# A change to a kernel

A Trainium2 kernel in raw Bass. Each change is traced through the code before it is run; then its result is given, and at the end why.

## The inputs

From the reference program:

~~~python
kernel_name = 'mk_adj_preln_d4_adj_r2_604ab9'
~~~

The reference program's inputs, by name, type and shape:

~~~text
x: float32 [4096, 128]
adj: float32 [4096, 4096]
L0_gnn_W: float32 [128, 128]
L0_gnn_b: float32 [128]
L0_gnn_gamma: float32 [128]
L0_gnn_beta: float32 [128]
L1_gnn_W: float32 [128, 128]
L1_gnn_b: float32 [128]
L2_gnn_W: float32 [128, 128]
L2_gnn_B: float32 [128]
L2_gnn_mu: float32 [1]
L2_gnn_sigma: float32 [1]
L3_gnn_weight: float32 [128, 128]
L3_gnn_bias: float32 [128]
~~~

## The kernel

This version passes the check below. Parts that the changes do not touch are left out, as marked.

~~~python
import concourse.bass as bass
from concourse import mybir
from contextlib import ExitStack
P = 128
N = 4096
PANEL = 512
NP = N // PANEL
B = PANEL // P
NBLK = N // P
TILE_SLOTS = 9
S_SLOTS = 3
KEEP_AT, USE_AT = (0, 2, 3, 5), (-8, -6, -5, -4)
ONES_AHEAD = 2
KEPT_LOAD_AHEAD = 9
Y_SLOTS = 2
MAIN_BANKS, CHAIN_BANKS, SMALL_BANKS = 3, 2, 3
ROW_SUMS_BANK = ("main", 1)
IN, L0, L1A, L1B, L2, L3 = "input", 0, 1, 2, 3, 4
LN_EPS = 1e-5
BN_EPS = 1e-5
DEG_EPS = 1e-6
TINY = 1e-18
CUTOFF = 0.5
LAST_ROW_AFTER = (L0, 0, 4)
X_PAIR_BEHIND_VISIT = {NP - 1: 1, 2 * NP - 1: 2, 4 * NP - 1: 3}
FIRST_ROW = ("norm 0 norm 1", "scale 0 transpose 0", "scale 1 support 0", "transpose 1 support 1", "", "", "", "")
INPUT_ORDERS = {0: ("norm",), 4: ("scale", "transpose"), 5: ("support",)}
LN_SLOTS = 8
KEPT = ("x..x..x.",
        "x...x...",
        "xxx.x...",
        "xxx..x..",
        ".x.x.xx.",
        "xx...xxx",
        "x..xx..x",
        "x..x...x")
HOLD = 7
def kept_in_dram(i, j):
    return KEPT[i][j] == "x"
def early_layer0(i, j):
    return j == i + 1 and i < 3
STAGES = {
    IN: [(0, "norm"), (0, "scale"), (0, "transpose"), (0, "support")],
    "batch_norm": [(0, "bn_apply"), (2, "untranspose"), (2, "norm"), (3, "scale")],
    L1A: [(2, "dense")],
    L1B: [(1, "dense"), (2, "norm"), (4, "transpose"), (6, "support")],
    L2: [(1, "untranspose"), (2, "norm")],
    L3: [(2, "dense")],
}
MAKES = {("batch_norm", "scale"): (L1A, 2), (L1A, "dense"): (L1B, 2),
         (L1B, "support"): (L2, 2), (L2, "norm"): (L3, 1)}
def sweeps():
    up = range(NP)
    fresh_last = lambda i, rest: [*range(i - 1), *rest, *range(max(i - 1, 0), i)]
    rows = [(i, j, False, j <= i or early_layer0(i, j)) for i in up
            for j in ([0] if i == 1 else []) + fresh_last(i, range(NP - 1, i, -1))[:7 if i != 1 else 6] + [i]]
    l0 = [(i, j, True, False) for i in up for j in range(i + 1, NP) if not early_layer0(i, j)]
    l1a = [(i, j, True, False) for j in up for i in (0, 1)] + [(1, 0, False, True)]
    l1a += [(i, j, True, j < i) for i in range(2, NP) for j in fresh_last(i, range(i, NP))]
    turn = [(1, 1), (2, 2), (0, 0), (1, 0), (2, 1), (2, 0)]
    turn += [(i, j) for i in range(3, NP) for j in fresh_last(i, [i])]
# ... lines 62 to 65 left out
class Step:
    def __init__(self, kind, layer=None, i=0, j=0, visit=None, k=None, e=None, bank=None, bank_uses=0, bank_free=None,
                 first=False, last=False, operand=None, products=0, ready=None, stages=None,
                 norm=None, ev=None, ev_free=0, rows=None, rows_free=0, ht=None, ht_free=0, ht_e=None,
                 support=None, diag_free=0, chain_count=0, main_count=0, n=None):
        self.kind, self.layer = kind, layer
        self.i, self.j, self.visit = i, j, visit
        self.k = k
        self.e, self.bank, self.bank_uses = e, bank, bank_uses
        self.bank_free = bank_free
        self.first, self.last = first, last
        self.operand, self.ready = operand, ready
        self.products, self.stages = products, stages
# ... lines 79 to 86 left out
class Planner:
    def __init__(self):
        self.steps, self.visits = [], []
        self.tick = 0
        self.count = dict.fromkeys(["product", "main", "chain", "small", "norm", "first_norms", "result", "biased"], 0)
        self.readers = {"ev": [], "rows": [], "ht": []}
        self.open = []
        self.late = []
        self.made_by, self.due, self.made = {}, {}, {}
        self.silu_norms = []
        self.row_adds, self.row_visit = 0, None
        self.groups, self.bank_user = {}, {}
        self.size = {}
    def emit(self, kind, **fields):
        self.steps.append(Step(kind, **fields))
        return self.steps[-1]
    def small(self, kind, **fields):
        e = self.count["small"]
        self.count["small"] += 1
        return self.emit(kind, e=e, bank=e % SMALL_BANKS, bank_uses=e // SMALL_BANKS, **fields)
    def take(self, buffer):
        readers = self.readers[buffer]
        readers.append(None)
        n = len(readers) - 1
        return {buffer: n, buffer + "_free": readers[n - 2] + 1 if n >= 2 else 0}
    def stage(self, panel):
        _, what = panel.stages.pop(0)
        layer, i = panel.layer, panel.i
        if what == "dense":
# ... lines 116 to 122 left out
            if layer == L1B:
                panel.biased = s.biased
                panel.silu = s.silu = len(self.silu_norms)
                s.silu_free = self.silu_norms[s.silu - 2] + 1 if s.silu >= 2 else 0
                self.silu_norms.append(None)
            if layer == L3:
# ... lines 129 to 137 left out
        elif what == "norm":
            s = self.emit("norm", layer=layer, i=i, norm=self.count["norm"], rows=None, e=None)
            self.count["norm"] += 1
            if layer == L1B:
                half = self.take("rows")
                panel.rows, s.rows, s.rows_free = half["rows"], half["rows"], half["rows_free"]
            if layer in ("batch_norm", L2):
                s.e = panel.e
# ... lines 146 to 150 left out
        elif what == "scale":
# ... lines 152 to 154 left out
            if layer == IN:
                half = self.take("rows")
                panel.rows, s.rows, s.rows_free = half["rows"], half["rows"], half["rows_free"]
            made_by = ("norm", panel.norm)
        elif what == "transpose":
# ... lines 160 to 172 left out
    def begin(self, layer, i, start, **fields):
        panel = Step("panel", layer=layer, i=i, stages=[(start + d, w) for d, w in STAGES[layer]], **fields)
        self.open.append(panel)
        return panel
    def first_sweep(self, rows):
        inputs = [Step("panel", layer=IN, i=i, stages=list(STAGES[IN])) for i in range(NP)]
        visit_of = {}
        def run(orders):
            words = orders.split()
            while words:
                what, i = words.pop(0), int(words.pop(0))
                if what == "product":
                    j = int(words.pop(0))
                    self.product(visit_of[i, j], L0, i, j, "chain")
                elif what == "degree_row":
                    self.made["degree_row", i] = self.small("degree_row", i=i).e
                else:
                    assert inputs[i].stages[0][1] == what, (what, i)
                    self.stage(inputs[i])
        for i in range(NP):
            if i == 0:
                orders = FIRST_ROW
            else:
                todo = [f"product {i} 0", f"product {i - 1} {i - 1}"][::1 if i > 1 else -1]
                todo += [f"product {i - 2} {i - 1}"] if i >= 2 and early_layer0(i - 2, i - 1) else []
                todo += [f"product {i} {j}" for j in range(1, i)]
                todo.insert(3, f"degree_row {i - 1}")
                orders, given = [], 0
                for n in range(NP):
                    upto = -(-(n + 1) * len(todo) // NP) if n < NP - 1 else len(todo)
                    upto = upto if n >= NP - 2 else min(upto, len(todo) - 1)
                    inputs_now = [f"{what} {i + 1}" for what in INPUT_ORDERS.get(n, ()) if i + 1 < NP]
                    orders.append(" ".join(todo[given:upto] + inputs_now))
# ... lines 206 to 222 left out
    def run_due(self):
        for panel in self.open:
            while panel.stages and panel.stages[0][0] <= self.tick:
                self.stage(panel)
        self.open = [p for p in self.open if p.stages]
        ready = [t for t in self.late if self.due.get((t[1], t[3]), 1 << 30) <= self.tick]
        kept = [t for t in self.late if t[0] <= len(self.visits) - (HOLD)]
        if kept or ready:
            for t in ready + [t for t in kept if t not in ready]:
                self.late.remove(t)
                self.product(*t, "chain")
            self.run_due()
    def take_until(self, made, what):
        while what not in made:
            self.stage(next(panel for panel in self.open if panel.stages))
    def need(self, layer, j):
        self.take_until(self.made_by, (layer, j))
# ... lines 240 to 252 left out
        last = g.products == self.size[key]
# ... lines 254 to 279 left out
    def radial_steps(self):
# ... lines 281 to 284 left out
        seeds, masks, freed, before = [], [], [], 0
# ... lines 286 to 288 left out
        def place(k, order, step):
            at.setdefault(k, []).append((order, step))
        for n, s in enumerate(keeps + uses):
# ... lines 292 to 295 left out
            if keep or not kept_in_dram(s.i, s.j):
# ... lines 297 to 306 left out
                counts["cleared"] += s.i == s.j
                ready = ("masked", counts["masked"], counts["cleared"] if s.i == s.j else 0)
                for kind, k, order in (("radial_seed", seed, n), ("radial_newton", newton, n + 0.1),
                                       ("radial_exp", exp, n + 1.4), ("radial_mask", mask, n + 1.5)):
# ... lines 311 to 313 left out
                if keep:
                    slot_stores[slot] += 1
                    step = Step("radial_store", **fields)
                    step.ready = ready
                    place(mask + 1, n + 1.7, step)
                    stored[s.i, s.j] = (slot, slot_stores[slot])
                    freed.append((mask + 1, ("stored", slot, slot_stores[slot])))
            else:
                slot_loads[slot] += 1
                before = max(before, s.k - KEPT_LOAD_AHEAD)
                step = Step("radial_load", **fields)
                step.free, step.stored = free[1], stored[s.i, s.j]
                place(before, n, step)
                ready = ("loaded", slot, slot_loads[slot])
            if not keep:
                s.n, s.ready = n, ready
                freed.append((s.k, ("used", s.k + 1)))
        for n, s in enumerate(s for s in products if s.layer == L3 and s.i == s.j):
            s.ones = n + 1
            place(s.k - ONES_AHEAD, -1, Step("add_ones", visit=s.visit, i=s.i, j=s.j))
# ... lines 334 to 340 left out
    def tile_loads(self):
        first, last = {}, {}
        for v in self.visits:
            v.k = v.radial = v.added = 0
        for t, s in enumerate(self.steps):
            uses_tile = s.kind in ("row_add", "radial_seed", "radial_newton", "radial_mask", "add_ones") or s.kind == "product" and s.layer != L2
            if not uses_tile:
                continue
            v = self.visits[s.visit]
            if s.kind == "product":
                v.k = s.k + 1
            elif s.kind == "row_add":
                v.added = s.adds + (s.n == 0)
                if s.n == 1:
                    last[s.before] = max(last[s.before], t)
            elif s.kind == "radial_mask":
                v.radial = s.ready[1]
            first.setdefault(s.visit, t)
            last[s.visit] = t
        loads, at = {}, -1
        in_slot, turns = [None] * (TILE_SLOTS + 1), [0] * (TILE_SLOTS + 1)
        for v, visit in enumerate(self.visits):
            if v not in first:
                continue
            slots = range(TILE_SLOTS + (v < self.layer0_visits))
            slot = min(slots, key=lambda n: -1 if in_slot[n] is None else last[in_slot[n]])
            visit.slot, visit.before = slot, in_slot[slot]
            turns[slot] += 1
            visit.turn = turns[slot]
            if visit.before is not None:
                at = max(at, last[visit.before])
                assert at < first[v], ("a tile is kept too long", v)
            in_slot[slot] = v
            loads.setdefault(at, []).append(v)
        steps = [Step("load", visit=v) for v in loads.get(-1, [])]
# ... lines 376 to 379 left out
    def run(self):
# ... lines 381 to 385 left out
        for n, (main, chain, tiles) in enumerate(all_sweeps):
# ... lines 387 to 391 left out
            if main == L1A:
                self.made["bias3"] = self.small("batch_norm").e
                for i in range(NP):
                    self.begin("batch_norm", i, self.tick + i)
                while (L1A, 0) not in self.made_by:
                    self.run_due()
                    self.tick += 1
            self.run_due()
            for i, j, m, ch in tiles:
# ... lines 401 to 409 left out
                if ch:
                    if self.due.get((chain, j), 1 << 30) <= self.tick:
                        self.product(v, chain, i, j, "chain")
                    else:
                        self.late.append((v, chain, i, j))
                self.run_due()
# ... lines 416 to 421 left out
def graph_layers_kernel(nc, x_in, adj_in, w0, b0, gamma, beta, w1, b1, w2, b2, mu, sigma, w3, b3, out):
    fp32, bf16 = mybir.dt.float32, mybir.dt.bfloat16
    ACT = mybir.ActivationFunctionType
    ALU = mybir.AluOpType
    steps, visits = Planner().run()
    with ExitStack() as ctx:
        def sb(name, shape):
            return ctx.enter_context(nc.sbuf_tensor(name, shape, fp32))
        def sem(name):
            return ctx.enter_context(nc.semaphore(name))
        kept = nc.dram_tensor("kept_weights", [NP, NP, P, B, PANEL], fp32, kind="Internal").ap()
# ... lines 433 to 450 left out
        bias3_in = sb("bias3_in", [1, P])
        col_vec = sb("col_vec", [P, 2])
        radial_in = sb("radial_in", [1, 2])
        radial = sb("radial", [P, 5])
        ident = sb("ident", [P, P])
        ones = sb("ones", [P, P])
        bias3 = sb("bias3", [P, P])
        tiny = sb("tiny", [P, 1])
        minus_half = sb("minus_half", [P, NBLK])
        row_sum = sb("row_sum", [P, NBLK])
        deg_in = sb("deg_in", [P, NBLK])
        d0 = sb("d0", [P, NBLK])
        deg3_in = sb("deg3_in", [P, 2, NBLK])
        d3 = sb("d3", [P, NBLK])
        ln_stats = sb("ln_stats", [P, B, 6])
        ln_mv = sb("ln_mv", [P, B, 2])
        ln_var = sb("ln_var", [P, LN_SLOTS, B])
        ln_negmean = sb("ln_negmean", [P, LN_SLOTS, B])
        ln_rstd = sb("ln_rstd", [P, LN_SLOTS, B])
        ln_scale = sb("ln_scale", [P, B])
        ln_shift = sb("ln_shift", [P, LN_SLOTS, B])
        bn_stats = sb("bn_stats", [P, NP, 6])
        bn_mv = sb("bn_mv", [P, 2])
        bn_var = sb("bn_var", [P, 1])
        bn_rstd = sb("bn_rstd", [P, 1])
        bn_affine = sb("bn_affine", [P, 3])
        def psum(name):
            return ctx.enter_context(nc.psum_tensor(name, [P, PANEL], fp32))
        banks = {("main", b): psum(f"main_{b}") for b in range(MAIN_BANKS)}
        banks.update({("chain", b): psum(f"chain_{b}") for b in range(CHAIN_BANKS)})
        small = [psum(f"small_{b}") for b in range(SMALL_BANKS)]
        row_sums = banks[ROW_SUMS_BANK][:, 0:NBLK]
        def by_block(ap):
            return ap.rearrange("p (b n) -> p b n", b=B)
        tile_loaded = [sem(f"tile_loaded_{s}") for s in range(TILE_SLOTS + 1)]
        x_loaded = [sem(f"x_loaded_{n}") for n in range(NP // 2)]
        first_consts_loaded = sem("first_consts_loaded")
        consts_loaded = sem("consts_loaded")
        zeroed = sem("zeroed")
        consts_made = sem("consts_made")
        ones_added = sem("ones_added")
        support0_biased = sem("support0_biased")
        activated = sem("activated")
        products_done = sem("products_done")
        small_done = sem("small_done")
        small_taken = [sem(f"small_taken_{b}") for b in range(SMALL_BANKS)]
        main_taken = sem("main_taken")
        chain_taken = sem("chain_taken")
        rows_added = sem("rows_added")
        folds_done = sem("folds_done")
        sums_read = sem("sums_read")
        blocks_added = sem("blocks_added")
        layer0_out = sem("layer0_out")
        bn_applied = sem("bn_applied")
        normed = sem("normed")
        variance_ready = sem("variance_ready")
        rstd_ready = sem("rstd_ready")
        shift_ready = sem("shift_ready")
        degree_ready = sem("degree_ready")
        operand0_ready = sem("operand0_ready")
        diag_ready = sem("diag_ready")
        degree3_in_ready = sem("degree3_in_ready")
        degree3_raw = sem("degree3_raw")
        bn_variance_ready = sem("bn_variance_ready")
        bn_rstd_ready = sem("bn_rstd_ready")
        bn_affine_ready = sem("bn_affine_ready")
        radial_ready = sem("radial_ready")
        recip_seeded = sem("recip_seeded")
        recip_done = sem("recip_done")
        exp_done = sem("exp_done")
        weights_masked = sem("weights_masked")
        diagonal_cleared = sem("diagonal_cleared")
        weights_stored = [sem(f"weights_stored_{s}") for s in range(S_SLOTS)]
# ... lines 524 to 527 left out
        def on_all(v):
            return v.rearrange("(a n) -> a n", a=1).broadcast_to([P, P])
# ... lines 530 to 535 left out
        CONSTS_LOADED = 16 * len(consts)
        CONSTS_MADE = 4
        def wait_loaded(engine, v):
            engine.wait_ge(tile_loaded[visits[v].slot], 16 * visits[v].turn)
        def tile_of(v):
            slot = visits[v].slot
            return tiles[:, slot, :, :] if slot < TILE_SLOTS else weights[:, S_SLOTS - 1, :, :]
        def wait_taken(engine, e):
            engine.wait_ge(small_taken[e % SMALL_BANKS], e // SMALL_BANKS + 1)
        def wait_slot_free(engine, free):
            if free is None:
                return
            if free[0] == "stored":
                engine.wait_ge(weights_stored[free[1]], 16 * free[2])
            else:
                engine.wait_ge(products_done, free[1])
        def wait_weights(engine, ready):
            if ready[0] == "loaded":
                engine.wait_ge(weights_loaded[ready[1]], 16 * ready[2])
            else:
                engine.wait_ge(weights_masked, ready[1])
                if ready[2]:
                    engine.wait_ge(diagonal_cleared, ready[2])
        block = ctx.enter_context(nc.Block())
        @block.sync
        def _(sp):
            def load_x(pair):
                pair_blocks = slice(2 * B * pair, 2 * B * pair + 2 * B)
                sp.dma_start(x[:, pair_blocks, :], x_in[:, pair_blocks, :]).then_inc(x_loaded[pair], 16)
            load_x(0)
            for s in steps:
                if s.kind == "load":
                    v = visits[s.visit]
                    if v.before is not None:
                        old = visits[v.before]
                        if old.k:
                            sp.wait_ge(products_done, old.k)
                        if old.added:
                            sp.wait_ge(rows_added, old.added)
                        if old.radial:
                            sp.wait_ge(weights_masked, old.radial)
                    sp.dma_start(tile_of(s.visit), adj_in[v.i, v.j, :, :, :]).then_inc(tile_loaded[v.slot], 16)
                    if s.visit in X_PAIR_BEHIND_VISIT:
                        load_x(X_PAIR_BEHIND_VISIT[s.visit])
                elif s.kind == "radial_load":
                    sp.wait_ge(weights_stored[s.stored[0]], 16 * s.stored[1])
                    wait_slot_free(sp, s.free)
                    sp.dma_start(weights[:, s.n % S_SLOTS, :, :], kept[s.i, s.j, :, :, :])\
                        .then_inc(weights_loaded[s.n % S_SLOTS], 16)
        @block.gpsimd
        def _(pool):
            nc.gpsimd.memset(ident[:, :], 0.0).then_inc(zeroed, 1)
            nc.gpsimd.memset(ones[:, :], 1.0).then_inc(consts_made, 1)
            nc.gpsimd.memset(tiny[:, :], TINY).then_inc(consts_made, 1)
            nc.gpsimd.memset(minus_half[:, :], -0.5).then_inc(consts_made, 1)
            pool.wait_ge(zeroed, 1)
            nc.gpsimd.affine_select(out=ident[:, :], in_=ident[:, :], compare_op=ALU.not_equal, fill=1.0, base=0,
                                    pattern=[[-1, P]], channel_multiplier=1).then_inc(consts_made, 1)
            pool.wait_ge(consts_made, CONSTS_MADE)
            pool.wait_ge(first_consts_loaded, 32)
            for s in steps:
                if s.kind == "support" and s.layer == IN:
                    wait_taken(pool, s.e)
                    support = support0[:, B * s.i:B * s.i + B, :]
                    nc.gpsimd.tensor_tensor(support, support, bias_rows[:, 2, :].unsqueeze(1).broadcast_to([P, B, P]), ALU.add)\
                        .then_inc(support0_biased, 1)
                elif s.kind == "norm":
                    h = s.norm % LN_SLOTS
                    pool.wait_ge(variance_ready, s.norm + 1)
                    nc.gpsimd.tensor_tensor(ln_rstd[:, h, :], ln_var[:, h, :], minus_half[:, 0:B], ALU.pow)\
                        .then_inc(rstd_ready, 1)
                    if s.layer in (IN, "batch_norm"):
                        pool.wait_ge(rstd_ready, s.norm + 1)
                        nc.gpsimd.tensor_tensor(ln_shift[:, h, :], ln_negmean[:, h, :], ln_rstd[:, h, :], ALU.mult)\
                            .then_inc(shift_ready, 1)
                elif s.kind == "degrees":
                    blocks = slice(B * s.i, B * s.i + B)
                    pool.wait_ge(sums_read, s.i + 1)
                    nc.gpsimd.tensor_tensor(d0[:, blocks], deg_in[:, blocks], minus_half[:, 0:B], ALU.pow)\
# ... lines 615 to 619 left out
                elif s.kind == "batch_norm":
                    pool.wait_ge(bn_variance_ready, 1)
                    nc.gpsimd.tensor_tensor(bn_rstd[:, :], bn_var[:, :], minus_half[:, 0:1], ALU.pow)\
                        .then_inc(bn_rstd_ready, 1)
                elif s.kind == "radial_mask" and s.i == s.j:
                    pool.wait_ge(weights_masked, s.ready[1])
                    w = weights[:, s.n % S_SLOTS, :, :]
# ... lines 627 to 630 left out
        def _(act):
            order = [0]
            def then(ins):
                order[0] += 1
                ins.then_inc(act_order, 1)
                act.wait_ge(act_order, order[0])
# ... lines 637 to 642 left out
            for s in steps:
                if s.kind in ("transpose", "degree_row") or s.kind == "support" and s.layer == IN:
                    act.wait_ge(small_done, s.e + 1)
                blocks = slice(B * s.i, B * s.i + B)
                if s.kind == "chain_evacuate":
                    act.wait_ge(products_done, s.k + 1)
# ... lines 649 to 652 left out
                elif s.kind == "transpose":
                    if s.ht_free:
                        act.wait_ge(small_done, s.ht_free)
                    nc.scalar.activation(rows_t[:, s.ht % 2, :], small[s.bank][:, :], ACT.Copy)\
                        .then_inc(small_taken[s.bank], 1)
                elif s.kind == "support" and s.layer == IN:
                    nc.scalar.activation(support0[:, blocks, :], by_block(small[s.bank][:, :]), ACT.Copy)\
                        .then_inc(small_taken[s.bank], 1)
# ... lines 661 to 678 left out
                elif s.kind == "scale":
                    h = s.norm % LN_SLOTS
                    act.wait_ge(shift_ready, s.first_norms + 1)
                    if s.layer == IN and s.rows_free:
                        act.wait_ge(small_done, s.rows_free)
                    for b in range(B):
                        to = rows[:, s.rows % 2, b, :] if s.layer == IN else operand_of[L1A][:, B * s.i + b, :]
                        last = nc.scalar.activation(to, x[:, B * s.i + b, :], ACT.Relu, scale=ln_rstd[:, h, b:b + 1],
                                                    bias=ln_shift[:, h, b:b + 1])
                    last.then_inc(normed, 1)
                elif s.kind == "bn_apply":
# ... lines 690 to 692 left out
                    nc.scalar.activation(sums_t[:, s.ev % 2, :], partial[:, s.i, :], ACT.Relu,
                                         scale=bn_affine[:, 0:1], bias=bn_affine[:, 2:3]).then_inc(bn_applied, 1)
                elif s.kind == "dense" and s.layer == L1A:
                    silu_table = True
                    wait_taken(act, s.e)
                    to = operand_of[L1B][:, blocks, :]
                    nc.scalar.activation(to, to, ACT.Silu).then_inc(activated, 1)
                elif s.kind == "dense" and s.layer == L1B:
                    silu_table = True
                    wait_taken(act, s.e)
                    to = silu[:, s.silu % 2, :, :]
                    nc.scalar.activation(to, to, ACT.Silu).then_inc(activated, 1)
                elif s.kind == "dense" and s.layer == L3:
                    wait_taken(act, s.e)
                    act.dma_start(out[PANEL * s.i:PANEL * s.i + PANEL, :].rearrange("(b p) f -> p b f", p=P),
                                  scratch[:, s.result % 2, :, :]).then_inc(stored[s.result % 2], 16)
                elif s.kind == "radial_seed":
# ... lines 710 to 715 left out
                    if silu_table:
                        nc.scalar.preload_act_table_set("natural_log_exp_and_others")
                        silu_table = False
                    then(nc.scalar.activation(y, tile_of(s.visit), ACT.Ln, bias=tiny[:, 0:1]))
                    nc.scalar.activation(y, y, ACT.Exp, scale=-1.0).then_inc(recip_seeded, 1)
                elif s.kind == "radial_exp":
# ... lines 722 to 725 left out
                    act.wait_ge(recip_done, s.m + 1)
                    then(nc.scalar.activation(y, y, ACT.Square, bias=radial[:, 2:3]))
                    nc.scalar.activation(y, y, ACT.Exp, scale=radial[:, 4:5]).then_inc(exp_done, 1)
                elif s.kind == "radial_store":
# ... lines 730 to 735 left out
        def _(dve):
            order = [0]
            def then(ins):
                order[0] += 1
                ins.then_inc(dve_order, 1)
                dve.wait_ge(dve_order, order[0])
            def over_blocks(ap):
                return ap.unsqueeze(2).broadcast_to([P, B, P])
            def layer_norm(s, to):
                h = s.norm % LN_SLOTS
                xs = x[:, B * s.i:B * s.i + B, :]
                for b in range(B):
                    last = nc.vector.bn_stats(ln_stats[:, b, :], xs[:, b, :])
                then(last)
                for b in range(B):
                    last = nc.vector.bn_aggr(ln_mv[:, b, :], ln_stats[:, b, :])
                then(last)
                if s.layer in (IN, "batch_norm"):
                    if s.norm >= LN_SLOTS:
                        dve.wait_ge(normed, s.norm - LN_SLOTS + 1)
                    then(nc.vector.tensor_scalar(ln_negmean[:, h, :], ln_mv[:, :, 0], -1.0, None, ALU.mult))
                    nc.vector.tensor_scalar(ln_var[:, h, :], ln_mv[:, :, 1], LN_EPS, None, ALU.add)\
                        .then_inc(variance_ready, 1)
                    return
                nc.vector.tensor_scalar(ln_var[:, h, :], ln_mv[:, :, 1], LN_EPS, None, ALU.add)\
                    .then_inc(variance_ready, 1)
                then(nc.vector.tensor_tensor(scratch[:, s.norm % 2, :, :], xs, over_blocks(ln_mv[:, :, 0]), ALU.subtract))
                dve.wait_ge(rstd_ready, s.norm + 1)
                scale = ln_rstd[:, h, :]
                if s.layer == L2:
                    then(nc.vector.tensor_tensor(ln_scale[:, :], scale, d3[:, B * s.i:B * s.i + B], ALU.mult))
                    scale = ln_scale[:, :]
                nc.vector.scalar_tensor_tensor(out=to, in0=scratch[:, s.norm % 2, :, :], scalar=0.0, in1=over_blocks(scale),
                                               op0=ALU.max, op1=ALU.mult).then_inc(normed, 1)
            def add_bias(to, s, n):
                dve.wait_ge(small_done, s.e + 1)
                return nc.vector.tensor_tensor(to, by_block(small[s.bank][:, :]),
                                               bias_rows[:, n, :].unsqueeze(1).broadcast_to([P, B, P]), ALU.add)
            dve.wait_ge(consts_made, CONSTS_MADE)
            for s in steps:
                blocks = slice(B * s.i, B * s.i + B)
                if s.kind == "row_add":
                    acc = row_acc[:, s.i % 2, :, :]
                    wait_loaded(dve, s.visit)
                    tile = tile_of(s.visit)
                    if s.n == 1:
                        if s.i >= 2:
                            dve.wait_ge(folds_done, s.i - 1)
                        nc.vector.tensor_tensor(acc, tile_of(s.before), tile, ALU.add).then_inc(rows_added, 1)
                    elif s.n:
                        dve.wait_ge(rows_added, s.adds - 1)
                        nc.vector.tensor_tensor(acc, acc, tile, ALU.add).then_inc(rows_added, 1)
                    if s.last:
                        dve.wait_ge(rows_added, s.adds)
                        then(nc.vector.tensor_tensor(acc[:, 0:2, :], acc[:, 0:2, :], acc[:, 2:4, :], ALU.add))
                        nc.vector.tensor_tensor(acc[:, 0, :], acc[:, 0, :], acc[:, 1, :], ALU.add)\
                            .then_inc(blocks_added, 1)
                elif s.kind == "layer3_degrees":
                    dve.wait_ge(sums_read, NP)
                    then(nc.vector.tensor_scalar(deg3_in[:, 0, :], row_sum[:, :], 1.0, None, ALU.add))
                    then(nc.vector.tensor_scalar(deg3_in[:, 1, :], deg3_in[:, 0, :], 0.0, None, ALU.is_gt))
                    nc.vector.tensor_scalar(deg3_in[:, 0, :], deg3_in[:, 0, :], 1e-30, None, ALU.max)\
                        .then_inc(degree3_in_ready, 1)
                    dve.wait_ge(degree3_raw, 1)
                    then(nc.vector.tensor_tensor(d3[:, :], d3[:, :], deg3_in[:, 1, :], ALU.mult))
                    dve.wait_ge(consts_loaded, CONSTS_LOADED)
                elif s.kind == "layer0_evacuate":
                    part = partial[:, s.i, :]
                    dve.wait_ge(chain_taken, s.chain_count)
                    if s.k is not None:
                        dve.wait_ge(products_done, s.k + 1)
                        nc.vector.tensor_tensor(part, banks[s.bank][:, :], part, ALU.add)\
                            .then_inc(main_taken, 1)
                        dve.wait_ge(main_taken, s.i + 1)
                    wait_taken(dve, s.e)
                    then(nc.vector.tensor_tensor(part, part, degree_rows[:, s.i, :], ALU.mult))
                    nc.vector.bn_stats(bn_stats[:, s.i, :], part).then_inc(layer0_out, 1)
                elif s.kind == "batch_norm":
                    dve.wait_ge(layer0_out, NP)
                    then(nc.vector.bn_aggr(bn_mv[:, :], bn_stats[:, :, :].rearrange("p n s -> p (n s)")))
                    nc.vector.tensor_scalar(bn_var[:, :], bn_mv[:, 1:2], BN_EPS, None, ALU.add)\
                        .then_inc(bn_variance_ready, 1)
                    dve.wait_ge(bn_rstd_ready, 1)
                    dve.wait_ge(consts_loaded, CONSTS_LOADED)
                    then(nc.vector.tensor_tensor(bn_affine[:, 0:1], bn_rstd[:, :], col_vec[:, 0:1], ALU.mult))
                    then(nc.vector.tensor_tensor(bn_affine[:, 1:2], bn_mv[:, 0:1], bn_affine[:, 0:1], ALU.mult))
                    nc.vector.tensor_tensor(bn_affine[:, 2:3], col_vec[:, 1:2], bn_affine[:, 1:2], ALU.subtract)\
                        .then_inc(bn_affine_ready, 1)
                    dve.wait_ge(small_done, s.e + 1)
                    then(nc.vector.tensor_copy(radial[:, 0:2], small[s.bank][:, P:P + 2]))
                    then(nc.vector.reciprocal(radial[:, 2:3], radial[:, 0:1]))
                    then(nc.vector.tensor_scalar(radial[:, 3:4], radial[:, 1:2], radial[:, 1:2], -2.0, ALU.mult, ALU.mult))
                    nc.vector.reciprocal(radial[:, 4:5], radial[:, 3:4]).then_inc(radial_ready, 1)
                    nc.vector.tensor_copy(bias3[:, :], small[s.bank][:, 0:P]).then_inc(small_taken[s.bank], 1)
                elif s.kind == "main_evacuate":
# ... lines 831 to 834 left out
                    if s.chain_count:
                        dve.wait_ge(chain_taken, s.chain_count)
                        nc.vector.tensor_tensor(to, banks[s.bank][:, :], partial[:, s.i, :], ALU.add)\
                            .then_inc(main_taken, 1)
                    else:
                        nc.vector.tensor_copy(to, banks[s.bank][:, :]).then_inc(main_taken, 1)
                elif s.kind == "norm":
                    xs = x[:, blocks, :]
                    if s.layer == IN and s.i % 2 == 0:
                        dve.wait_ge(x_loaded[s.i // 2], 16)
                    if s.e is not None:
                        dve.wait_ge(small_done, s.e + 1)
                        nc.vector.tensor_tensor(xs, xs, by_block(small[s.e % SMALL_BANKS][:, :]), ALU.add)\
                            .then_inc(small_taken[s.e % SMALL_BANKS], 1)
                        wait_taken(dve, s.e)
                    if s.layer == L1B:
                        dve.wait_ge(activated, s.biased + 1)
                        then(nc.vector.tensor_tensor(xs, xs, silu[:, s.silu % 2, :, :], ALU.add))
                    if s.layer == L1B:
                        if s.rows_free:
                            dve.wait_ge(small_done, s.rows_free)
                        layer_norm(s, rows[:, s.rows % 2, :, :])
                    elif s.layer == L2:
                        layer_norm(s, operand_of[L3][:, blocks, :])
                    else:
                        layer_norm(s, None)
                elif s.kind == "dense" and s.layer == L1A:
                    add_bias(operand_of[L1B][:, blocks, :], s, 0).then_inc(small_taken[s.bank], 1)
                elif s.kind == "dense" and s.layer == L1B:
                    if s.silu_free:
                        dve.wait_ge(normed, s.silu_free)
                    add_bias(silu[:, s.silu % 2, :, :], s, 0).then_inc(small_taken[s.bank], 1)
                elif s.kind == "support" and s.layer != IN:
                    add_bias(operand_of[L2][:, blocks, :], s, 1).then_inc(small_taken[s.bank], 1)
                elif s.kind == "dense" and s.layer == L3:
                    xs = x[:, blocks, :]
                    if s.result == 0:
                        wait_taken(dve, s.bias3)
                    then(nc.vector.tensor_tensor(xs, xs, bias3[:, :].unsqueeze(1).broadcast_to([P, B, P]), ALU.add))
                    dve.wait_ge(small_done, s.e + 1)
                    if s.result >= 2:
                        dve.wait_ge(stored[s.result % 2], 16 * (s.result // 2))
                    for b in range(B):
                        n = B * s.i + b
                        last = nc.vector.scalar_tensor_tensor(
                            out=scratch[:, s.result % 2, b, :], in0=small[s.bank][:, b * P:b * P + P],
                            scalar=d3[:, n:n + 1], in1=x[:, n, :], op0=ALU.mult, op1=ALU.add)
                    last.then_inc(small_taken[s.bank], 1)
                elif s.kind == "add_ones":
                    wait_loaded(dve, s.visit)
                    for b in range(B):
                        on_diagonal = tile_of(s.visit)[:, b, b * P:b * P + P]
                        nc.vector.tensor_tensor(on_diagonal, on_diagonal, ident[:, :], ALU.add).then_inc(ones_added, 1)
                elif s.kind == "radial_newton":
                    y = recips[:, s.m % Y_SLOTS, :, :]
                    t = weights[:, s.n % S_SLOTS, :, :]
                    dve.wait_ge(recip_seeded, s.m + 1)
                    wait_slot_free(dve, s.free)
                    then(nc.vector.tensor_tensor(t, tile_of(s.visit), y, ALU.mult))
                    flat = lambda a: a.rearrange("p b n -> p (b n)")
                    nc.vector.scalar_tensor_tensor(out=flat(y), in0=flat(t), scalar=2.0, in1=flat(y),
                                                   op0=ALU.subtract, op1=ALU.mult).then_inc(recip_done, 1)
                elif s.kind == "radial_mask":
                    dve.wait_ge(exp_done, s.m + 1)
                    nc.vector.scalar_tensor_tensor(
                        out=weights[:, s.n % S_SLOTS, :, :], in0=tile_of(s.visit), scalar=CUTOFF,
                        in1=recips[:, s.m % Y_SLOTS, :, :], op0=ALU.is_lt, op1=ALU.mult).then_inc(weights_masked, 1)
        @block.tensor
        def _(pe):
            def wait_operand(made_by):
                what, n = made_by
                if what == "small":
                    wait_taken(pe, n)
                elif what == "activated":
                    pe.wait_ge(activated, n + 1)
                elif what == "norm":
                    pe.wait_ge(normed, n + 1)
            def wait_sums(ready):
                what, n = ready
                if what == "main":
                    pe.wait_ge(main_taken, n + 1)
                else:
                    pe.wait_ge(bn_applied, n)
            pe.wait_ge(consts_made, CONSTS_MADE)
            pe.wait_ge(first_consts_loaded, 32)
            for s in steps:
                if s.bank_uses:
                    pe.wait_ge(small_taken[s.bank], s.bank_uses)
                if s.kind == "product":
                    if s.layer == L2:
                        wait_weights(pe, s.ready)
                        moving = weights[:, s.n % S_SLOTS, :, :]
                    else:
                        wait_loaded(pe, s.visit)
                        moving = tile_of(s.visit)
                    if s.layer == L3 and s.i == s.j:
                        pe.wait_ge(ones_added, B * s.ones)
                    wait_operand(s.operand)
                    group, evacuations = s.bank_free
                    if s.first and s.bank == ROW_SUMS_BANK:
                        pe.wait_ge(sums_read, NP)
                    if s.first and evacuations:
                        pe.wait_ge(main_taken if group == "main" else chain_taken, evacuations)
                    bank = banks[s.bank]
                    for b in range(B):
                        if s.layer == L0:
                            pe.wait_ge(operand0_ready, B * s.operand[1] + b + 1)
                        last = nc.tensor.matmul(bank[:, :], operand_of[s.layer][:, B * s.j + b, :], moving[:, b, :],
                                                start=s.first and b == 0, stop=s.last and b == B - 1)
                    last.then_inc(products_done, 1)
                elif s.kind == "dense":
                    wait_sums(s.ready)
                    for b in range(B):
                        last = nc.tensor.matmul(small[s.bank][:, b * P:b * P + P],
                                                sums_t[:, s.ev % 2, b * P:b * P + P],
                                                w_sb[:, 3 if s.layer == L3 else 1, :], start=True, stop=True)
                    last.then_inc(small_done, 1)
                elif s.kind == "untranspose":
                    wait_sums(s.ready)
                    for b in range(B):
                        last = nc.tensor.transpose(small[s.bank][:, b * P:b * P + P],
                                                   sums_t[:, s.ev % 2, b * P:b * P + P], ident[:, :])
                    last.then_inc(small_done, 1)
                elif s.kind == "transpose":
                    pe.wait_ge(normed, s.norm + 1)
                    for b in range(B):
                        last = nc.tensor.transpose(small[s.bank][:, b * P:b * P + P], rows[:, s.rows % 2, b, :],
                                                   ident[:, :])
                    last.then_inc(small_done, 1)
                elif s.kind == "support":
                    w = 0 if s.layer == IN else 2
                    wait_taken(pe, s.ht_e)
                    for b in range(B):
                        last = nc.tensor.matmul(small[s.bank][:, b * P:b * P + P],
# ... lines 969 to 971 left out
                elif s.kind == "fold":
                    pe.wait_ge(blocks_added, s.i + 1)
                    for b in range(B):
                        last = nc.tensor.matmul(row_sums[:, B * s.i + b:B * s.i + b + 1],
# ... lines 976 to 978 left out
                elif s.kind == "degree_row":
                    pe.wait_ge(diag_ready, s.i + 1)
                    nc.tensor.matmul(small[s.bank][:, :], ones[:, :], diag[:, s.i % 2, :, :].rearrange("p b n -> p (b n)"),
                                     start=True, stop=True).then_inc(small_done, 1)
                elif s.kind == "batch_norm":
                    pe.wait_ge(consts_loaded, CONSTS_LOADED)
                    nc.tensor.matmul(small[s.bank][:, 0:P], ones[0:1, :], bias3_in[:, :], start=True, stop=True)
                    nc.tensor.matmul(small[s.bank][:, P:P + 2], ones[0:1, :], radial_in[0:1, :],
                                     start=True, stop=True).then_inc(small_done, 1)
_INS = ["x", "adj", "L0_gnn_W", "L0_gnn_b", "L0_gnn_gamma", "L0_gnn_beta", "L1_gnn_W", "L1_gnn_b", "L2_gnn_W",
        "L2_gnn_B", "L2_gnn_mu", "L2_gnn_sigma", "L3_gnn_weight", "L3_gnn_bias"]
_OUTS = [((4096, 128), "float32")]
def kernel(**inputs):
# ... lines 992 to 997 left out
    for name in _INS:
# ... lines 999 to 1004 left out
        args.append(nc.dram_tensor(f"in_{name}_dram", a.shape, _mybir.dt.from_np(a.dtype), kind="ExternalInput").ap())
    for i, (shape, dtype) in enumerate(_OUTS):
        dt = _mybir.dt.from_np(_np.dtype(dtype))
        args.append(nc.dram_tensor(f"out_{i}_dram", shape, dt, kind="ExternalOutput").ap())
# ... lines 1009 to 1013 left out
~~~

## The check

Each version is built for the chip and then run in the instruction-level simulator with its race detector on. The run must end, and the outputs must be finite and agree with the reference within bounds. A version can fail by a data race, a semaphore race, a deadlock, NaN or inf, wrong values, a read of memory that it has not written, or a refusal by the build. The simulator fills memory that was never written with NaN and refuses most reads of bytes that still belong to an earlier tile. The race detector takes semaphore waits and drains, with what follows from them, as order. Queue order serves between TensorE's matmuls and transposes, except in the row-tile case below; on another engine it does not order a compute instruction's write after an earlier compute instruction's read, whatever the distance. It also counts as data races, when nothing orders them, two engines on one PSUM bank and 32-partition quadrant, reads included; two matmuls from different row tiles of one tiling mode into one bank and quadrant; and two Pool instructions in which different Q7 cores both read or both write the same 16 partitions, the cores being counted from each operand's start partition. A wait on an engine's compute instruction covers its earlier compute instructions. Most reads of SBUF or PSUM bytes last written under another tensor's name are refused, padding included.

## Change 1, to the kernel above

~~~diff
--- before.py
+++ after.py
@@ -22,6 +22,7 @@
 TINY = 1e-18
 CUTOFF = 0.5
 LAST_ROW_AFTER = (L0, 0, 4)
+HALVED_VISITS = (NP - 1, 2 * NP - 1, 3 * NP - 1)
 X_PAIR_BEHIND_VISIT = {NP - 1: 1, 2 * NP - 1: 2, 4 * NP - 1: 3}
 FIRST_ROW = ("norm 0 norm 1", "scale 0 transpose 0", "scale 1 support 0", "transpose 1 support 1", "", "", "", "")
 INPUT_ORDERS = {0: ("norm",), 4: ("scale", "transpose"), 5: ("support",)}
@@ -484,6 +485,7 @@
             return ap.rearrange("p (b n) -> p b n", b=B)
         tile_loaded = [sem(f"tile_loaded_{s}") for s in range(TILE_SLOTS + 1)]
         x_loaded = [sem(f"x_loaded_{n}") for n in range(NP // 2)]
+        second_half_loaded = {v: sem(f"second_half_loaded_{v}") for v in HALVED_VISITS}
         first_consts_loaded = sem("first_consts_loaded")
         consts_loaded = sem("consts_loaded")
         zeroed = sem("zeroed")
@@ -574,7 +576,12 @@
                             sp.wait_ge(rows_added, old.added)
                         if old.radial:
                             sp.wait_ge(weights_masked, old.radial)
-                    sp.dma_start(tile_of(s.visit), adj_in[v.i, v.j, :, :, :]).then_inc(tile_loaded[v.slot], 16)
+                    if s.visit in HALVED_VISITS:
+                        halves = [(slice(0, 2), tile_loaded[v.slot]), (slice(2, 4), second_half_loaded[s.visit])]
+                    else:
+                        halves = [(slice(0, 4), tile_loaded[v.slot])]
+                    for part, loaded in halves:
+                        sp.dma_start(tile_of(s.visit)[:, part, :], adj_in[v.i, v.j, :, part, :]).then_inc(loaded, 16)
                     if s.visit in X_PAIR_BEHIND_VISIT:
                         load_x(X_PAIR_BEHIND_VISIT[s.visit])
                 elif s.kind == "radial_load":
@@ -782,14 +789,22 @@
                         if s.i >= 2:
                             dve.wait_ge(folds_done, s.i - 1)
                         nc.vector.tensor_tensor(acc, tile_of(s.before), tile, ALU.add).then_inc(rows_added, 1)
-                    elif s.n:
+                    elif s.n and not s.last:
                         dve.wait_ge(rows_added, s.adds - 1)
                         nc.vector.tensor_tensor(acc, acc, tile, ALU.add).then_inc(rows_added, 1)
-                    if s.last:
+                    elif s.last:
+                        first, second = tile[:, 0:2, :], tile[:, 2:4, :]
+                        half = acc[:, 0:2, :]
+                        then(nc.vector.tensor_tensor(half, half, first, ALU.add))
+                        if s.visit in HALVED_VISITS:
+                            dve.wait_ge(second_half_loaded[s.visit], 16)
+                        nc.vector.tensor_tensor(half, half, second, ALU.add).then_inc(rows_added, 1)
+                        dve.wait_ge(rows_added, s.adds)
+                        nc.vector.tensor_tensor(acc[:, 0, :], acc[:, 0, :], acc[:, 1, :], ALU.add)\
+                            .then_inc(blocks_added, 1)
+                    if s.n == NP - 2:
                         dve.wait_ge(rows_added, s.adds)
                         then(nc.vector.tensor_tensor(acc[:, 0:2, :], acc[:, 0:2, :], acc[:, 2:4, :], ALU.add))
-                        nc.vector.tensor_tensor(acc[:, 0, :], acc[:, 0, :], acc[:, 1, :], ALU.add)\
-                            .then_inc(blocks_added, 1)
                 elif s.kind == "layer3_degrees":
                     dve.wait_ge(sums_read, NP)
                     then(nc.vector.tensor_scalar(deg3_in[:, 0, :], row_sum[:, :], 1.0, None, ALU.add))
@@ -926,6 +941,8 @@
                         moving = weights[:, s.n % S_SLOTS, :, :]
                     else:
                         wait_loaded(pe, s.visit)
+                        if s.visit in HALVED_VISITS:
+                            pe.wait_ge(second_half_loaded[s.visit], 16)
                         moving = tile_of(s.visit)
                     if s.layer == L3 and s.i == s.j:
                         pe.wait_ge(ones_added, B * s.ones)
~~~

### Trace

1. Hunks in order.
 - `HALVED_VISITS` is the tuple (7, 15, 23) for NP = 8.
 - Three semaphores `second_half_loaded_7/15/23` are added.
 - The sync loop issues two DMAs for those visits: blocks 0:2 on `tile_loaded[v.slot]`, blocks 2:4 on the new semaphore. Other visits keep one DMA, written through `slice(0, 4)`.
 - The vector `row_add` branch is rebuilt. The fold of `acc` blocks 2:4 into 0:2 moves to `s.n == NP - 2`, and the last tile is added in two half-width instructions into `acc[:, 0:2, :]`.
 - The tensor `product` waits additionally for the second half.

2. Which tiles are visits 7, 15 and 23? From `sweeps()`:
 - Row 0 gives `fresh_last(0, 7..1)`, seven entries, then [0]: visits 0 to 7, ending with (0,0).
 - Row 1 gives [0], then 7..2, then [1]: eight visits, 8 to 15, ending with (1,1).
 - Row 2 gives 0, 7..3, 1, then 2: visits 16 to 23, ending with (2,2).
 - Row 7 gives 0..5, 6, 7, also eight.
 The halved visits are therefore the last tiles of rows 0, 1 and 2. The line creating `row_add` steps is left out. The printed uses of `s.n` and `s.adds` fit n = 0..7 with seven additions per row.

3. DMA operands. `tile_of(v)` is [128, 4, 512], and `[:, part, :]` gives [128, 2, 512]. The source `adj_in[v.i, v.j, :, part, :]` has the same shape. Partitions stay in dim 0, dtypes match, and block 0:2 plus 2:4 cover the 8 KiB per partition exactly. For the unhalved case `slice(0, 4)` covers all of B = 4. Both sides are legal.

4. Can the second half overwrite a tile still in use? The waits on `products_done`, `rows_added` and `weights_masked` for `visit.before` stand ahead of the `for part, loaded` loop on the same queue. Both DMAs are issued after them, so both inherit those orders.

5. Could the two in-flight halves confuse a count? The Trainium skill's DMA page warns that two DMAs in flight on one semaphore can meet a wait with mixed increments. Here each half has its own semaphore. `tile_loaded[slot]` still gets 16 per turn, matching `16 * visits[v].turn`, and each new semaphore goes 0 to 16 once, matching waits for 16. No mixing arises.

6. Next occupant of a halved slot. Its load waits for `old.added`, which for visit 7 is rows_added ≥ 7 (14 for visit 15, 21 for visit 23). That increment is on the second half-add, which follows `dve.wait_ge(second_half_loaded[s.visit], 16)`. Both DMA writes are complete by then. The first half-add is wrapped in `then`, so its read of `first` is also complete before the increment. A product's `old.k` adds a second cover.

7. Row 0 traced on VectorE.
 - n = 0: no branch acts.
 - n = 1: `acc = before + tile`, rows_added becomes 1.
 - n = 2 to 5: each waits for `s.adds - 1`, adds all four blocks, counts 2 to 5.
 - n = 6: waits for 5, adds, count 6; then the new `if` waits for 6 and folds blocks 2:4 into 0:2 under `then`.
 - n = 7, last: first tile half into `half`, under `then`; second-half wait; second tile half into `half`, count 7; wait for 7; block 1 into block 0, increment `blocks_added`.
 The result is the sum of all 32 blocks in `acc[:, 0, :]`, with each block once. Fold at n = 6 plus two half-adds loses and duplicates nothing.

8. The removed wait at the last tile was `rows_added, s.adds - 1`. Is the first half-add ordered after the n = 6 writer? The fold waited for `s.adds` of n = 6 before it read, and the fold's `then` made the engine wait for its own completion. Later steps on this queue stay behind that wait. The read-after-write and write-after-read on `acc[:, 0:2, :]` are closed by a semaphore rather than by queue order, which the Trainium skill's VectorE page says does not make a same-engine read-after-write safe.

9. Second half-add against the first: same `half` region read and written; `then(...)` closes it. The final add against the second: `dve.wait_ge(rows_added, s.adds)` closes it. For row 1 the values are 13 at n = 6 and 14 at n = 7; for row 7, 55 and 56. In rows 3 to 7 the halved condition is false, and `wait_loaded` covers the whole tile because it came in one DMA.

10. Buffer reuse: row 2, n = 1, rewrites `row_acc` half 0 after `folds_done ≥ 1`, which the fold of row 0 raises after `blocks_added ≥ 1`. All earlier reads of blocks 2:4 precede that. Blocks 1 to 3 now end with other contents than before. The fold's operand lines are left out, but its passing form needed the total that only block 0 carried, and that total is still in block 0.

11. Do other readers of the halved tiles miss the new wait? PE products get it. `s.n == 1` reads `tile_of(s.before)`, the n = 0 tile, never the eighth. `add_ones` is for L3 visits only. The radial kinds read a tile after only older orders, and the `keeps` selection is left out. `radial_ready` comes from the batch_norm step, which waits for all layer 0 output and is emitted at L1A; a radial_exp needs those values, so radial work on visits 7, 15 or 23 within the first sweep would not fit the passing program. L1A visits have new numbers and one DMA.

12. Deadlock? The second DMA follows the first with no wait between. VectorE and PE wait only for it; SP's earlier waits are unchanged. Progress of rows 0 to 2 depends on nothing later. Three more semaphores on a list of several dozen stay below the 256 on the core, of which some are reserved. No SBUF is added.

13. Operand legality: the new additions are fp32 SBUF tensor_tensor with [128, 2, 512] operands starting at partition 0, all in one quadrant. The Trainium skill's hang condition, which needs SBUF inputs starting in different quadrants, is not met.

14. Weighing: no fault was found. The riskiest new access is the half-add of `second` on visits 7, 15 and 23, closed by `dve.wait_ge(second_half_loaded[s.visit], 16)`, with PE's matching wait for the products. The removed wait is replaced by the fold's `then`. The remaining doubt is the unseen creation of `row_add` and radial steps. The forecast is that the version passes.

Verdict before the run: it passes the check (chance of passing: 94 in 100).

### Result

The version passed the check. It also gave the right result on a Trainium2 chip.

## Why change 1 passed

A near version failed with a semaphore race:

~~~text
SemaphoreRace: DVE (I-2059) waits for semaphore $114 second_half_loaded >= 16, which can be met by SP (I-61) (incremented it to 16) and also by SP (I-77) (incremented it to 32): on hardware the wait may pass after either.
~~~

From that version to this one:

~~~diff
--- before.py
+++ after.py
@@ -486,5 +486,5 @@
         tile_loaded = [sem(f"tile_loaded_{s}") for s in range(TILE_SLOTS + 1)]
         x_loaded = [sem(f"x_loaded_{n}") for n in range(NP // 2)]
-        second_half_loaded = sem("second_half_loaded")
+        second_half_loaded = {v: sem(f"second_half_loaded_{v}") for v in HALVED_VISITS}
         first_consts_loaded = sem("first_consts_loaded")
         consts_loaded = sem("consts_loaded")
@@ -578,5 +578,5 @@
                             sp.wait_ge(weights_masked, old.radial)
                     if s.visit in HALVED_VISITS:
-                        halves = [(slice(0, 2), tile_loaded[v.slot]), (slice(2, 4), second_half_loaded)]
+                        halves = [(slice(0, 2), tile_loaded[v.slot]), (slice(2, 4), second_half_loaded[s.visit])]
                     else:
                         halves = [(slice(0, 4), tile_loaded[v.slot])]
@@ -798,5 +798,5 @@
                         then(nc.vector.tensor_tensor(half, half, first, ALU.add))
                         if s.visit in HALVED_VISITS:
-                            dve.wait_ge(second_half_loaded, 16 * (HALVED_VISITS.index(s.visit) + 1))
+                            dve.wait_ge(second_half_loaded[s.visit], 16)
                         nc.vector.tensor_tensor(half, half, second, ALU.add).then_inc(rows_added, 1)
                         dve.wait_ge(rows_added, s.adds)
@@ -943,5 +943,5 @@
                         wait_loaded(pe, s.visit)
                         if s.visit in HALVED_VISITS:
-                            pe.wait_ge(second_half_loaded, 16 * (HALVED_VISITS.index(s.visit) + 1))
+                            pe.wait_ge(second_half_loaded[s.visit], 16)
                         moving = tile_of(s.visit)
                     if s.layer == L3 and s.i == s.j:
~~~

The easiest place to break was the second DMA of each halved tile. Visits 7, 15 and 23 each issue one, and SP has no wait on an earlier one's completion in its `for part, loaded in halves` loop. The passing version gives each its own semaphore, `second_half_loaded = {v: sem(f"second_half_loaded_{v}") for v in HALVED_VISITS}`, so `dve.wait_ge(second_half_loaded[s.visit], 16)` can be met by one DMA only.

The near version shared one semaphore. The message says DVE's wait for 16 can be met by SP (I-61), which takes it to 16, and by SP (I-77), which takes it to 32. These are likely the second halves of visits 7 and 15. The Trainium skill's DMA page gives the rule: up to 16 SDMA engines finish independently, and with two DMAs in flight on one semaphore, increments of the later can fill the count of the earlier.

The rebuilt sum is right too. At `s.n == NP - 2` the fold waits for `s.adds` and completes under `then` before the last tile's first half is added. The second half-add raises `rows_added` after the new wait, and PE products wait for both halves. The simulator and the chip run both passed; no chip run of the near version is shown.

The trace in hindsight. Step 5 decided it: a separate semaphore for each halved tile's second half, each going from 0 to 16 once, which is exactly what the near version lacked. Steps 7 to 9 close the reordered sum; their counts (6 and 7, 13 and 14, 55 and 56) recount correctly under seven additions per row.

Step 8 holds: the fold's wait for `rows_added` and its `then` order the first half-add. Step 10 is inexact where it says that blocks 1 to 3 end with other contents: blocks 2 and 3 now lack the last tile, but block 1 still ends with the sum of blocks 1 and 3 of all eight tiles, added in another order. Its conclusion about block 0 stands.

Steps 2, 10 and 11 rested on left-out lines: the creation of `row_add`, the fold's operands and the choice of radial keeps. Step 11 argued partly from what would "fit the passing program". The pass settles those doubts for this kernel as run.

To carry over. When a load is split into several DMAs, check for each wait that any increment of its semaphore that it does not count is ordered after the wait or after the increments that it counts, as a completion semaphore for each DMA ensures, and that every reader of the second part waits for it.
